# A change to a kernel

A Trainium2 kernel in raw Bass. Each change is traced through the code before it is run; then its result is given, and at the end why.

## The inputs

From the reference program:

~~~python
kernel_name = 'mk_decoder_postln_d1_seqx_r8_23e088'
~~~

The reference program's inputs, by name, type and shape:

~~~text
x: float32 [4, 256, 256]
itok_BxS_13_99985: int32 [4, 256]
ctx_2048: float32 [4, 256, 256]
L0_attn_Wq: float32 [256, 256]
L0_attn_bq: float32 [256]
L0_attn_Wk: float32 [256, 256]
L0_attn_bk: float32 [256]
L0_attn_Wv: float32 [256, 256]
L0_attn_bv: float32 [256]
L0_attn_Wo: float32 [256, 256]
L0_attn_bo: float32 [256]
L0_ffn_w_fc: float32 [1024, 256]
L0_ffn_w_proj: float32 [256, 1024]
~~~

## The kernel

This version passes the check below. Parts that the changes do not touch are left out, as marked.

~~~python
from contextlib import ExitStack
import numpy as np
import concourse.bass as bass
from concourse import mybir
F32 = mybir.dt.float32
I32 = mybir.dt.int32
U8 = mybir.dt.uint8
BF16 = mybir.dt.bfloat16
ALU = mybir.AluOpType
ACT = mybir.ActivationFunctionType
AX = mybir.AxisListType
P = 128
B, T, F = 4, 256, 256
HEADS, DH = 4, 64
E = 4
HID = 1024
ST = T // P
KT = F // P
OT = HID // P
VOCAB = 12500
PER_EXPERT = VOCAB // E
EPS = 1e-5
QBLK = 64
QMAX = 15
SHRINKS = [float(np.float32(s)) for s in np.linspace(0.4, 1.0, 16)]
NS = len(SHRINKS)
WCOLS = 2 * HID * F // P
FC_COLS = WCOLS // 2
CH = 640
CH_END = (1024, 512)
CH_MAX = max(CH, *CH_END)
NCH = B + 2
STARTS = [c * CH for c in range(B)] + [B * CH, B * CH + CH_END[0]]
WBLK = WCOLS // P
LAG = 2
RING = 3
ROUND = 1.5 * 2.0 ** 23
CANDS_A1, CANDS_M2, CANDS_M1, CANDS_E2 = 10, 11, 13, 10
FAR = 1000.0
EARLY_OT = (STARTS[-1] - FC_COLS) // F
assert STARTS[-1] + CH_END[1] == WCOLS and STARTS[-1] == FC_COLS + EARLY_OT * F and B * CH >= FC_COLS
def build_decoder(nc, x, tok, ctx_w, Wq, bq, Wk, bk, Wv, bv, Wo, bo, w_fc, w_proj, out):
    with ExitStack() as ctx:
        def sb(name, shape, dt=F32):
            return ctx.enter_context(nc.sbuf_tensor(name, shape, dt))
        def bank(name):
            return ctx.enter_context(nc.psum_tensor(name, [P, 512], F32))
        def sem(name):
            return ctx.enter_context(nc.semaphore(name))
# ... lines 50 to 57 left out
        ident = sb("ident", [P, P])
        shrink = sb("shrink", [P, NS])
        mhalf = sb("mhalf", [P, ST])
        eps_s = sb("eps_s", [P, ST])
        w_nat = sb("w_nat", [P, WCOLS])
        wT = sb("wT", [P, WBLK, P])
        wide = sb("wide", [P, B, OT * T])
        prob = wide[:, 0, :].rearrange("p (h s t) -> p h s t", h=HEADS, s=ST)
        probT = wide[:, 1, :].rearrange("p (h s t) -> p h s t", h=HEADS, s=ST)
# ... lines 67 to 93 left out
        rstd = sb("rstd", [P, 4, ST])
        base = sb("base", [P, CH_MAX // QBLK])
        amax = sb("amax", [P, CH_MAX // QBLK])
        rbase = sb("rbase", [P, CH_MAX // QBLK])
        a_n = sb("a_n", [P, CH_MAX])
        z_s = sb("z_s", [P, RING, CH_MAX], U8)
        g_s = sb("g_s", [P, RING, CH_MAX])
        e_s = sb("e_s", [P, RING, CH_MAX])
        errs = sb("errs", [P, NS, CH_MAX // QBLK])
        emin = sb("emin", [P, CH_MAX // QBLK])
        cand = sb("cand", [P, NS, CH_MAX // QBLK])
        best = sb("best", [P, CH_MAX // QBLK])
        scale = sb("scale", [P, CH_MAX // QBLK])
        rscale = sb("rscale", [P, CH_MAX // QBLK])
        t_w = sb("t_w", [P, CH_MAX])
        wq_nat = sb("wq_nat", [P, CH_MAX])
        relu_s = sb("relu_s", [P, 2, 2, T])
        r3 = sb("r3", [P, 2, ST, F])
        y_out = sb("y_out", [P, 2, ST, F])
        tr_ps, pt_ps, s0_ps, s1_ps = (bank(n) for n in ("tr_ps", "pt_ps", "s0_ps", "s1_ps"))
        a_ps, b_ps, h_ps, y_ps = (bank(n) for n in ("a_ps", "b_ps", "h_ps", "y_ps"))
        s_ps = (s0_ps, s1_ps)
        cx_ps = (h_ps, y_ps)
        f1_ps = (s0_ps, s1_ps, a_ps, b_ps)
        f2_ps = (h_ps, y_ps, tr_ps, pt_ps)
        def two(ps):
            return ps[:, :].rearrange("p (a t) -> p a t", a=2)
        per = dict(
            x_loaded=16, xT_ready=1, xT_sb=1, xb_ready=1,
            q_ready=1, q_sb=KT, k_ready=1, k_sb=KT, v_ready=1, v_sb=1,
            s_ready=HEADS, nmax_ready=HEADS, p_sb=HEADS * ST, pt_ready=HEADS, pt_sb=HEADS,
            f_ready=1, rinv_ready=1, f_sb=1, fT_ready=1, fT_sb=KT, o_ready=1, r1_ready=1,
            bst1=ST, mv1=ST, ve1=1, rstd1=1, x1_ready=ST, x1T_ready=1, x1T_sb=E,
            h_ready=1, tanh_ready=1, u_ready=1, p_ready=1, pm_ready=E, y_ready=1, r2_ready=1,
            bst2=ST, mv2=ST, ve2=1, rstd2=1, x2_ready=ST, x2T_ready=1, x2T_sb=1, x2_kept=16,
            f1_ready=OT // 2, relu_ready=OT // 2, h2_ready=OT // 2, f2_ready=1, r3_ready=1,
            bst3=ST, mv3=ST, ve3=1, rstd3=1, y_sb=ST, even_y_kept=16, odd_y_kept=16,
            amax_ready=1, base_ready=1, rbase_ready=1, ratio_ready=1, a_ready=1,
            z_ready=NS, g_ready=NS, e_ready=NS, err_ready=NS,
            emin_ready=1, ne_ready=1, cand_ready=1, best_ready=1, scale_ready=1, rscale_ready=1,
            tw_ready=1, tc_ready=1, qw_ready=1, deq_ready=1, ddq_ready=1, wq_ready=1,
            wT_ready=2, wT_sb=2,
        )
        S = {name: sem(name) for name in per}
        once = {name: sem(name) for name in (
            "wqk_loaded", "wvo_loaded", "b_loaded", "bo_loaded", "cx_loaded", "tok_loaded", "fc0_loaded", "fc1_loaded",
            "proj_loaded", "zero_ready", "ident_ready", "const_ready", "shrink_ready", "bqh_ready",
            "below_ready", "mask_ready", "cxT_ready", "cxT_sb")}
        primed = dict(r1_ready=1, x2T_sb=1, x2_kept=1, wT_ready=1, wT_sb=1,
                      wq_ready=1, relu_ready=OT // 2)
        def wait(eng, name, b, n):
            eng.wait_ge(S[name], b * per[name] + n + primed.get(name, 0))
        dve_tick = sb("dve_tick", [P, 4])
        pool_tick = sb("pool_tick", [P, NS])
        def slot(b, n):
            return n - 1 if n < 3 else 2 + b % 2
        y_kept = ("even_y_kept", "odd_y_kept")
        def width(c):
            return CH_END[c - B] if isinstance(c, int) and c >= B else CH
        def start(c):
            return STARTS[c] if isinstance(c, int) else c * CH
        def chunk(t, c):
            return t[:, bass.ds(start(c), width(c))]
        def blocks(t):
            return t.rearrange("p (n i) -> p n i", i=QBLK)
        def over(t, c):
            n = width(c) // QBLK
            return t[:, 0:n].unsqueeze(2).broadcast_to([P, n, QBLK])
        block = ctx.enter_context(nc.Block())
        @block.sync
        def _(sp):
            def load_x(b):
                sp.dma_start(x_nat[:, :, :].rearrange("p (a s) f -> p a s f", a=1),
                             x[bass.ds(b, 1), :, :].rearrange("a (s p) f -> p a s f", p=P)
                             ).then_inc(S["x_loaded"], 16)
            def reload_x(b):
                wait(sp, "xT_ready", b - 1, 1)
                wait(sp, "xb_ready", b - 1, 1)
                load_x(b)
            def keep_x2(b):
                wait(sp, "x2_ready", b, ST)
                sp.dma_start(x2_all[:, bass.ds(b, 1), :, :],
                             x2[:, :, :].rearrange("p (a s) f -> p a s f", a=1)).then_inc(S["x2_kept"], 16)
            def rows(w):
                return w.rearrange("(k p) n -> p k n", p=P)
            for name, n in primed.items():
                sp.sem_inc(S[name], n)
            load_x(0)
            half = FC_COLS // 2
            for c in range(2):
                sp.dma_start(w_nat[:, c * half:(c + 1) * half].rearrange("p (o i) -> p o i", i=F),
                             w_fc[c * HID // 2:(c + 1) * HID // 2, :].rearrange("(o p) i -> p o i", p=P)
                             ).then_inc(once[f"fc{c}_loaded"], 16)
                if c == 0:
                    sp.dma_start(wq_s[:, :, :], rows(Wq)).then_inc(once["wqk_loaded"], 16)
                    sp.dma_start(wk_s[:, :, :], rows(Wk)).then_inc(once["wqk_loaded"], 16)
                    for s, d in ((bq_s, bq), (bk_s, bk), (bv_s, bv)):
                        sp.dma_start(s[:, :], d.rearrange("(k p) -> p k", p=P), allow_slow_non_contiguous=True
                                     ).then_inc(once["b_loaded"], 16)
                    sp.dma_start(wv_s[:, :, :], rows(Wv)).then_inc(once["wvo_loaded"], 16)
                    sp.dma_start(bo_bc[:, :], bo.rearrange("(a f) -> a f", a=1).broadcast_to([P, F])
                                 ).then_inc(once["bo_loaded"], 16)
                    sp.dma_start(tok_bc[:, :], tok.rearrange("b t -> (b t)").rearrange("(a n) -> a n", a=1)
                                 .broadcast_to([P, B * T])).then_inc(once["tok_loaded"], 16)
                    sp.dma_start(cx_nat, ctx_w.rearrange("e (k p) d -> p e k d", p=P)
                                 ).then_inc(once["cx_loaded"], 16)
                    sp.dma_start(wo_s[:, :, :], rows(Wo)).then_inc(once["wvo_loaded"], 16)
            for d in range(KT):
                sp.dma_start(w_nat[:, FC_COLS:WCOLS].rearrange("p (o d j) -> p o d j", d=KT, j=P)[:, :, d, :],
                             w_proj[d * P:(d + 1) * P, :].rearrange("p (o j) -> p o j", j=P)
                             ).then_inc(once["proj_loaded"], 16)
            reload_x(1)
            with sp.Fori(0, B - 2) as b:
                reload_x(b + 2)
                keep_x2(b)
            keep_x2(B - 2)
            keep_x2(B - 1)
            with sp.Fori(0, B // 2) as i:
                for j in range(2):
                    b = i * 2 + j
                    wait(sp, "y_sb", b, ST)
                    sp.dma_start(out[bass.ds(b, 1), :, :].rearrange("a (s p) f -> p a s f", p=P),
                                 y_out[:, j:j + 1, :, :]).then_inc(S[y_kept[j]], 16)
            for j in range(2):
                wait(sp, y_kept[j], B // 2 - 1, 16)
        @block.gpsimd
        def _(pool):
            pool.memset(ident[:, :], 0.0).then_inc(once["zero_ready"], 1)
            pool.memset(mhalf[:, :], -0.5).then_inc(once["const_ready"], 1)
            pool.memset(eps_s[:, :], EPS).then_inc(once["const_ready"], 1)
            pool.wait_ge(once["zero_ready"], 1)
            pool.affine_select(out=ident[:, :], in_=ident[:, :], compare_op=ALU.not_equal, fill=1.0,
                               base=0, pattern=[[-1, P]], channel_multiplier=1).then_inc(once["ident_ready"], 1)
            pool.wait_ge(once["const_ready"], 2)
            def inv_std(b, n):
                i = slot(b, n)
                wait(pool, f"mv{n}", b, ST)
                pool.tensor_tensor(veps[:, i, :], mv[:, i, :, 1], eps_s[:, :], ALU.add).then_inc(S[f"ve{n}"], 1)
                wait(pool, f"ve{n}", b, 1)
                pool.tensor_tensor(rstd[:, i, :], veps[:, i, :], mhalf[:, :], ALU.pow
                                   ).then_inc(S[f"rstd{n}"], 1)
            def with_bias(b):
                wait(pool, "x_loaded", b, 16)
                wait(pool, "r1_ready", b, 0)
                pool.tensor_tensor(xb[:, :, :], x_nat[:, :, :],
                                   bo_bc[:, :].unsqueeze(1).broadcast_to([P, ST, F]), ALU.add
                                   ).then_inc(S["xb_ready"], 1)
            def candidates(c, k0, k1):
                for k in range(k0, k1):
                    if k == 0 or k >= RING:
                        if k == 0:
                            wait(pool, "a_ready", c, 1)
                        else:
                            wait(pool, "g_ready", c, k - RING + 1)
                        pool.tensor_tensor(pool_tick[:, k:k + 1], mhalf[:, 0:1], mhalf[:, 0:1], ALU.add)
                    pool.tensor_scalar(z_s[:, k % RING, 0:width(c)], a_n[:, 0:width(c)], -1.0 / SHRINKS[k],
                                       float(QMAX), ALU.mult, ALU.add).then_inc(S["z_ready"], 1)
            def dequantize(c, step):
                w = width(c)
                if step == 0:
                    wait(pool, "wT_ready", c, 0)
                    wait(pool, "qw_ready", c, 1)
                    pool.tensor_tensor(blocks(t_w[:, 0:w]), blocks(t_w[:, 0:w]), over(scale, c), ALU.mult
                                       ).then_inc(S["deq_ready"], 1)
                elif step == 1:
                    pool.wait_ge(once["const_ready"], 2)
                    wait(pool, "deq_ready", c, 1)
                    pool.tensor_tensor(t_w[:, 0:w], t_w[:, 0:w], chunk(w_nat, c), ALU.subtract
                                       ).then_inc(S["ddq_ready"], 1)
                else:
                    pool.wait_ge(once["const_ready"], 2)
                    wait(pool, "ddq_ready", c, 1)
                    pool.tensor_tensor(wq_nat[:, 0:w], t_w[:, 0:w], chunk(w_nat, c), ALU.add
                                       ).then_inc(S["wq_ready"], 1)
            def candidates_and_dequantize(c):
                candidates(c, 0, 3)
                dequantize(c - 1, 0)
                candidates(c, 3, 5)
                dequantize(c - 1, 1)
                candidates(c, 5, 7)
                dequantize(c - 1, 2)
            pool.wait_ge(once["bo_loaded"], 16)
            with_bias(0)
            candidates(0, 0, CANDS_A1)
            inv_std(0, 1)
            candidates(0, CANDS_A1, NS)
            with pool.Fori(0, B - 1) as b:
                with_bias(b + 1)
                candidates_and_dequantize(b + 1)
                candidates(b + 1, 7, CANDS_M2)
                inv_std(b, 2)
                candidates(b + 1, CANDS_M2, CANDS_M1)
                inv_std(b + 1, 1)
                candidates(b + 1, CANDS_M1, NS)
            candidates_and_dequantize(B)
            candidates(B, 7, CANDS_E2)
            inv_std(B - 1, 2)
            candidates(B, CANDS_E2, NS)
            candidates_and_dequantize(B + 1)
            candidates(B + 1, 7, NS)
            for b in range(B):
                inv_std(b, 3)
        @block.scalar
        def _(act):
            def absolute(c):
                wait(act, "ratio_ready", c, 1)
                act.activation(a_n[:, 0:width(c)], a_n[:, 0:width(c)], ACT.Abs).then_inc(S["a_ready"], 1)
            def squares(c, k0, k1):
                for k in range(k0, k1):
                    wait(act, "g_ready", c, k + 1)
                    if k >= RING:
                        wait(act, "err_ready", c, k - RING + 1)
                    act.activation(e_s[:, k % RING, 0:width(c)], g_s[:, k % RING, 0:width(c)], ACT.Square,
                                   bias=-QMAX * SHRINKS[k]).then_inc(S["e_ready"], 1)
            def copy_xT(b):
                wait(act, "xT_ready", b, 1)
                act.copy(xT[:, :, :], two(tr_ps)).then_inc(S["xT_sb"], 1)
            def copy_qk(b):
                wait(act, "q_ready", b, 1)
                for k in range(KT):
                    act.activation(qT[:, k, :], two(a_ps)[:, k, :], ACT.Identity, bias=bqh[:, k:k + 1],
                                   scale=0.5).then_inc(S["q_sb"], 1)
                wait(act, "k_ready", b, 1)
                for k in range(KT):
                    act.activation(kTs[:, k, :], two(b_ps)[:, k, :], ACT.Identity, bias=bk_s[:, k:k + 1]
                                   ).then_inc(S["k_sb"], 1)
            def copy_v(b):
                wait(act, "v_ready", b, 1)
                act.copy(v_s[:, :, :], two(pt_ps)).then_inc(S["v_sb"], 1)
            def exps(b, h):
                wait(act, "nmax_ready", b, h + 1)
                for s in range(ST):
                    act.activation(prob[:, h, s, :], two(s_ps[h % 2])[:, s, :], ACT.Exp,
                                   bias=nmax[:, h, s:s + 1], accum_out=rsum[:, h, s:s + 1]
                                   ).then_inc(S["p_sb"], 1)
            def copy_probT(b, h):
                wait(act, "pt_ready", b, h + 1)
                act.copy(probT[:, h, :, :], two(pt_ps)).then_inc(S["pt_sb"], 1)
            def copy_featT(b):
                wait(act, "fT_ready", b, 1)
                for k in range(KT):
                    act.activation(featT[:, k, :], two(tr_ps)[:, k, :], ACT.Identity, bias=bv_s[:, k:k + 1]
                                   ).then_inc(S["fT_sb"], 1)
            def tanh(b):
                wait(act, "h_ready", b, 1)
                act.activation(tanh_s[:, :, :], two(h_ps), ACT.Tanh, scale=0.5).then_inc(S["tanh_ready"], 1)
            def copy_x2T(b):
                wait(act, "x2T_ready", b, 1)
                act.copy(x2T[:, :, bass.ds(b * T, T)], two(tr_ps)).then_inc(S["x2T_sb"], 1)
            def copy_wT(c, i, ps):
                n = min(4, width(c) // P - 4 * i)
                at = (STARTS[c] // P if isinstance(c, int) else c * (CH // P)) + 4 * i
                wait(act, "wT_ready", c, i + 1)
                act.copy(wT[:, bass.ds(at, n), :], ps[:, 0:n * P].rearrange("p (j n) -> p j n", n=P)
                         ).then_inc(S["wT_sb"], 1)
            def copy_cxT(e):
                act.wait_ge(once["cxT_ready"], e + 1)
                act.copy(cxT[:, e, :, :], two(cx_ps[e % 2])).then_inc(once["cxT_sb"], 1)
# ... lines 352 to 376 left out
            with act.Fori(0, B - 1) as b:
# ... lines 378 to 391 left out
                exps(n, 3)
                copy_wT(b, 0, y_ps)
                squares(n, 5, 6)
                copy_probT(n, 2)
                copy_wT(b, 1, y_ps)
                squares(n, 6, 7)
                copy_probT(n, 3)
# ... lines 399 to 401 left out
                copy_x2T(b)
                squares(n, 12, NS)
            def hidden(b, between=()):
                for j in range(OT // 2):
                    wait(act, "f1_ready", b, j + 1)
                    act.activation(relu_s[:, j % 2, :, :], two(f1_ps[j]), ACT.Relu).then_inc(S["relu_ready"], 1)
                    for c, k in between[2 * j:2 * j + 1]:
                        squares(c, k, k + 1)
                    wait(act, "relu_ready", b, j + 1)
                    act.activation(h2T[:, b, 2 * j:2 * j + 2, :], relu_s[:, j % 2, :, :], ACT.Square
                                   ).then_inc(S["h2_ready"], 1)
                    for c, k in between[2 * j + 1:2 * j + 2]:
                        squares(c, k, k + 1)
            b = B - 1
            absolute(B)
            squares(B, 0, 4)
            tanh(b)
            copy_wT(b, 0, y_ps)
            copy_wT(b, 1, y_ps)
            squares(B, 4, CANDS_E2 - 1)
            hidden(0, [(B, CANDS_E2 - 1), (B, CANDS_E2)])
            copy_x2T(b)
            hidden(1, [(B, k) for k in range(CANDS_E2 + 1, CANDS_E2 + 5)])
            hidden(2, [(B, k) for k in range(CANDS_E2 + 5, NS)])
            absolute(B + 1)
            hidden(3, [(B + 1, k) for k in range(3)])
            squares(B + 1, 3, 10)
            copy_wT(B, 0, s0_ps)
            copy_wT(B, 1, s1_ps)
            squares(B + 1, 10, NS)
            copy_wT(B + 1, 0, s0_ps)
        @block.vector
        def _(dve):
            for k in range(NS):
                dve.memset(shrink[:, k:k + 1], SHRINKS[k]).then_inc(once["shrink_ready"], 1)
            def normalize_chunk(c):
                n, w = width(c) // QBLK, width(c)
                dve.tensor_reduce(amax[:, 0:n], blocks(chunk(w_nat, c)), AX.X, ALU.max,
                                  apply_absolute_value=True).then_inc(S["amax_ready"], 1)
                wait(dve, "amax_ready", c, 1)
                dve.tensor_scalar(base[:, 0:n], amax[:, 0:n], 1e-8, 1.0 / QMAX, ALU.max, ALU.mult
                                  ).then_inc(S["base_ready"], 1)
                wait(dve, "base_ready", c, 1)
                dve.reciprocal(rbase[:, 0:n], base[:, 0:n]).then_inc(S["rbase_ready"], 1)
                wait(dve, "rbase_ready", c, 1)
                dve.tensor_tensor(blocks(a_n[:, 0:w]), blocks(chunk(w_nat, c)), over(rbase, c),
                                  ALU.mult).then_inc(S["ratio_ready"], 1)
            def candidates(c, k0, k1):
                w = width(c)
                for k in range(k0, k1):
                    if k == 0:
                        wait(dve, "a_ready", c, 1)
                    wait(dve, "z_ready", c, k + 1)
                    if k >= RING:
                        wait(dve, "e_ready", c, k - RING + 1)
                    dve.scalar_tensor_tensor(g_s[:, k % RING, 0:w], z_s[:, k % RING, 0:w], SHRINKS[k],
                                             a_n[:, 0:w], ALU.mult, ALU.add).then_inc(S["g_ready"], 1)
                    if k >= LAG:
                        sum_errors(c, k - LAG)
            def sum_errors(c, k):
                n, w = width(c) // QBLK, width(c)
                wait(dve, "e_ready", c, k + 1)
                dve.tensor_reduce(errs[:, k, 0:n], blocks(e_s[:, k % RING, 0:w]), AX.X, ALU.add
                                  ).then_inc(S["err_ready"], 1)
            def choose_scale(c):
                for k in range(NS - LAG, NS):
                    sum_errors(c, k)
                n, w = width(c) // QBLK, width(c)
                wait(dve, "err_ready", c, NS)
                dve.tensor_reduce(emin[:, 0:n], errs[:, :, 0:n].rearrange("p k n -> p n k"), AX.X, ALU.min
                                  ).then_inc(S["emin_ready"], 1)
                wait(dve, "emin_ready", c, 1)
                dve.tensor_tensor(cand[:, :, 0:n], errs[:, :, 0:n],
                                  emin[:, 0:n].unsqueeze(1).broadcast_to([P, NS, n]), ALU.not_equal
                                  ).then_inc(S["ne_ready"], 1)
                wait(dve, "ne_ready", c, 1)
                dve.scalar_tensor_tensor(cand[:, :, 0:n], cand[:, :, 0:n], FAR,
                                         shrink[:, :].unsqueeze(2).broadcast_to([P, NS, n]), ALU.mult, ALU.add
                                         ).then_inc(S["cand_ready"], 1)
                wait(dve, "cand_ready", c, 1)
                dve.tensor_reduce(best[:, 0:n], cand[:, :, 0:n].rearrange("p k n -> p n k"), AX.X, ALU.min
                                  ).then_inc(S["best_ready"], 1)
                wait(dve, "best_ready", c, 1)
                dve.tensor_tensor(scale[:, 0:n], best[:, 0:n], base[:, 0:n], ALU.mult
                                  ).then_inc(S["scale_ready"], 1)
                wait(dve, "scale_ready", c, 1)
                dve.reciprocal(rscale[:, 0:n], scale[:, 0:n]).then_inc(S["rscale_ready"], 1)
            def quantize(c):
                n, w = width(c) // QBLK, width(c)
                wait(dve, "rscale_ready", c, 1)
                wait(dve, "wq_ready", c, 0)
                dve.tensor_tensor(blocks(t_w[:, 0:w]), blocks(chunk(w_nat, c)), over(rscale, c), ALU.mult
                                  ).then_inc(S["tw_ready"], 1)
                wait(dve, "tw_ready", c, 1)
                dve.tensor_scalar(t_w[:, 0:w], t_w[:, 0:w], float(QMAX), -float(QMAX), ALU.min, ALU.max
                                  ).then_inc(S["tc_ready"], 1)
                wait(dve, "tc_ready", c, 1)
                dve.tensor_scalar(t_w[:, 0:w], t_w[:, 0:w], ROUND, -ROUND, ALU.add, ALU.add
                                  ).then_inc(S["qw_ready"], 1)
            def maxima(b, h):
                wait(dve, "s_ready", b, h + 1)
                dve.tensor_reduce(nmax[:, h, :], two(s_ps[h % 2]), AX.X, ALU.max, negate=True
                                  ).then_inc(S["nmax_ready"], 1)
            def inverse_sums(b):
                wait(dve, "p_sb", b, HEADS * ST)
                dve.reciprocal(rinv[:, :, :], rsum[:, :, :]).then_inc(S["rinv_ready"], 1)
            def features(b):
                wait(dve, "f_ready", b, 1)
                wait(dve, "rinv_ready", b, 1)
                for s in range(ST):
                    ins = dve.tensor_tensor(
                        feat[:, s, :].rearrange("p (h d) -> p h d", d=DH),
                        two(a_ps)[:, s, :].rearrange("p (h d) -> p h d", d=DH),
                        rinv[:, :, s].unsqueeze(2).broadcast_to([P, HEADS, DH]), ALU.mult)
                ins.then_inc(S["f_sb"], 1)
            def statistics(b, src, n):
                for s in range(ST):
                    dve.bn_stats(bst[:, slot(b, n), s, :], src[:, s, :]).then_inc(S[f"bst{n}"], 1)
                wait(dve, f"bst{n}", b, ST)
                dve.memset(dve_tick[:, slot(b, n):slot(b, n) + 1], 0.0)
                for s in range(ST):
                    dve.bn_aggr(mv[:, slot(b, n), s, :], bst[:, slot(b, n), s, :]).then_inc(S[f"mv{n}"], 1)
            def normalized(b, dst, src, n, done):
                wait(dve, f"rstd{n}", b, 1)
                i = slot(b, n)
                for s in range(ST):
                    dve.tensor_scalar(dst[:, s, :], src[:, s, :], mv[:, i, s, 0:1], rstd[:, i, s:s + 1],
                                      ALU.subtract, ALU.mult).then_inc(S[done], 1)
            def residual1(b):
                wait(dve, "o_ready", b, 1)
                wait(dve, "xb_ready", b, 1)
                dve.tensor_tensor(r1[:, :, :], two(b_ps), xb[:, :, :], ALU.add).then_inc(S["r1_ready"], 1)
                wait(dve, "r1_ready", b, 1)
                statistics(b, r1, 1)
            def masked(dst, src, b, done):
                for e in range(E):
                    dve.tensor_tensor(dst[:, e, :, :], src,
                                      mask[:, e, bass.ds(b * T, T)].unsqueeze(1).broadcast_to([P, KT, T]),
                                      ALU.mult).then_inc(S[done], 1)
            def expert_inputs(b):
                wait(dve, "x1T_ready", b, 1)
                masked(x1T, two(tr_ps), b, "x1T_sb")
            def gate(b):
                wait(dve, "tanh_ready", b, 1)
                dve.scalar_tensor_tensor(u_s[:, :, :], tanh_s[:, :, :], 1.0, two(h_ps), ALU.add, ALU.mult
                                         ).then_inc(S["u_ready"], 1)
                wait(dve, "u_ready", b, 1)
                dve.scalar_tensor_tensor(p_s[:, :, :], u_s[:, :, :], 0.5, two(h_ps), ALU.mult, ALU.mult
                                         ).then_inc(S["p_ready"], 1)
                wait(dve, "p_ready", b, 1)
                masked(pm, p_s[:, :, :], b, "pm_ready")
            def residual2(b):
                wait(dve, "y_ready", b, 1)
                dve.tensor_tensor(r2[:, :, :], two(y_ps), x1[:, :, :], ALU.add).then_inc(S["r2_ready"], 1)
                wait(dve, "r2_ready", b, 1)
                statistics(b, r2, 2)
            def second_norm(b):
                wait(dve, "x2_kept", b, 0)
                normalized(b, x2, r2, 2, "x2_ready")
            def masks():
                dve.wait_ge(once["tok_loaded"], 16)
                for dst, op, edge in ((mask[:, 0, :], ALU.is_lt, 1), (below[:, 0, :], ALU.is_lt, 2),
                                      (below[:, 1, :], ALU.is_lt, 3), (mask[:, 3, :], ALU.is_ge, 3)):
                    dve.tensor_scalar(dst, tok_bc[:, :], float(edge * PER_EXPERT), None, op
                                      ).then_inc(once["below_ready"], 1)
                dve.wait_ge(once["below_ready"], 4)
                dve.tensor_tensor(mask[:, 1, :], below[:, 0, :], mask[:, 0, :], ALU.subtract
                                  ).then_inc(once["mask_ready"], 1)
                dve.tensor_tensor(mask[:, 2, :], below[:, 1, :], below[:, 0, :], ALU.subtract
                                  ).then_inc(once["mask_ready"], 1)
            dve.wait_ge(once["shrink_ready"], NS)
            dve.wait_ge(once["fc0_loaded"], 16)
            normalize_chunk(0)
            dve.wait_ge(once["b_loaded"], 48)
            dve.tensor_scalar(bqh[:, :], bq_s[:, :], 0.5, None, ALU.mult).then_inc(once["bqh_ready"], 1)
            candidates(0, 0, 3)
            maxima(0, 0)
# ... lines 579 to 586 left out
            candidates(0, 7, 9)
            residual1(0)
            candidates(0, 9, 10)
            normalized(0, x1, r1, 1, "x1_ready")
            candidates(0, 10, NS)
            choose_scale(0)
            dve.wait_ge(once["mask_ready"], 2)
            dve.wait_ge(once["fc1_loaded"], 16)
            dve.wait_ge(once["proj_loaded"], 32)
            with dve.Fori(0, B - 1) as b:
                n = b + 1
                normalize_chunk(n)
                quantize(b)
                expert_inputs(b)
                candidates(n, 0, 2)
                maxima(n, 0)
                maxima(n, 1)
                candidates(n, 2, 4)
                maxima(n, 2)
                candidates(n, 4, 5)
                maxima(n, 3)
                candidates(n, 5, 6)
                gate(b)
                candidates(n, 6, 9)
                inverse_sums(n)
                features(n)
                candidates(n, 9, 10)
                residual2(b)
                candidates(n, 10, 11)
                second_norm(b)
                candidates(n, 11, 12)
                residual1(n)
                candidates(n, 12, 13)
                normalized(n, x1, r1, 1, "x1_ready")
                candidates(n, 13, NS)
                choose_scale(n)
            b = B - 1
            normalize_chunk(B)
            quantize(B - 1)
            expert_inputs(b)
            candidates(B, 0, 4)
            gate(b)
            candidates(B, 4, CANDS_E2 - 1)
            residual2(b)
            candidates(B, CANDS_E2 - 1, CANDS_E2)
            second_norm(b)
            candidates(B, CANDS_E2, NS)
            choose_scale(B)
            normalize_chunk(B + 1)
            quantize(B)
            candidates(B + 1, 0, NS)
            choose_scale(B + 1)
            quantize(B + 1)
            c, w = B + 1, width(B + 1)
            wait(dve, "qw_ready", c, 1)
            dve.tensor_tensor(blocks(t_w[:, 0:w]), blocks(t_w[:, 0:w]), over(scale, c), ALU.mult
                              ).then_inc(S["deq_ready"], 1)
            wait(dve, "deq_ready", c, 1)
            dve.tensor_tensor(t_w[:, 0:w], t_w[:, 0:w], chunk(w_nat, c), ALU.subtract
                              ).then_inc(S["ddq_ready"], 1)
            wait(dve, "ddq_ready", c, 1)
            wait(dve, "wT_ready", c, 0)
            dve.tensor_tensor(wq_nat[:, 0:w], t_w[:, 0:w], chunk(w_nat, c), ALU.add
                              ).then_inc(S["wq_ready"], 1)
            def residual3(b):
                wait(dve, "f2_ready", b, 1)
                if b >= 2:
                    wait(dve, "y_sb", b - 2, ST)
                dve.tensor_tensor(r3[:, b % 2, :, :], two(f2_ps[b]), x2_all[:, b, :, :], ALU.add
                                  ).then_inc(S["r3_ready"], 1)
                wait(dve, "r3_ready", b, 1)
                statistics(b, r3[:, b % 2, :, :], 3)
            def third_norm(b):
                if b >= 2:
                    wait(dve, y_kept[b % 2], b // 2 - 1, 16)
                normalized(b, y_out[:, b % 2, :, :], r3[:, b % 2, :, :], 3, "y_sb")
# ... lines 663 to 669 left out
        def _(pe):
            def turn(ps, src, done):
                for k in range(KT):
                    for s in range(ST):
                        ins = pe.transpose(ps[:, k * T + s * P:k * T + (s + 1) * P],
                                           src[:, s, k * P:(k + 1) * P], ident[:, :])
                ins.then_inc(done, 1)
            def project(ps, wgt, src, done):
                for m in range(KT):
                    for k in range(KT):
                        ins = pe.matmul(two(ps)[:, m, :], wgt[:, k, m * P:(m + 1) * P], src[:, k, :],
                                        start=(k == 0), stop=(k == KT - 1))
                ins.then_inc(done, 1)
            def project_rows(ps, src, wgt, done):
                for s in range(ST):
                    for k in range(KT):
                        ins = pe.matmul(two(ps)[:, s, :], src[:, k, s * P:(s + 1) * P], wgt[:, k, :],
                                        start=(k == 0), stop=(k == KT - 1))
                ins.then_inc(done, 1)
            def turn_x(b):
                wait(pe, "x_loaded", b, 16)
                if not (isinstance(b, int) and b == 0):
                    wait(pe, "x2T_sb", b - 1, 0)
                turn(tr_ps, x_nat, S["xT_ready"])
            def qkv(b):
                wait(pe, "xT_sb", b, 1)
                project(a_ps, wq_s, xT, S["q_ready"])
                project(b_ps, wk_s, xT, S["k_ready"])
                if isinstance(b, int) and b == 0:
                    pe.wait_ge(once["wvo_loaded"], 32)
                project_rows(pt_ps, xT, wv_s, S["v_ready"])
            def scores(b, h):
                if h == 0:
                    wait(pe, "q_sb", b, KT)
                    wait(pe, "k_sb", b, KT)
                if h >= 2:
                    wait(pe, "p_sb", b, ST * (h - 1))
                lo = h % 2 * DH
                for s in range(ST):
                    ins = pe.matmul(two(s_ps[h % 2])[:, s, :], qT[lo:lo + DH, h // 2, s * P:(s + 1) * P],
                                    kTs[lo:lo + DH, h // 2, :], start=True, stop=True)
                ins.then_inc(S["s_ready"], 1)
            def turn_probs(b, h):
                wait(pe, "p_sb", b, ST * (h + 1))
                if h == 0:
                    wait(pe, "v_sb", b, 1)
                else:
                    wait(pe, "pt_sb", b, h)
                turn(pt_ps, prob[:, h, :, :], S["pt_ready"])
            def mix(b, h):
                wait(pe, "pt_sb", b, h + 1)
                for s in range(ST):
                    for k in range(ST):
                        ins = pe.matmul(two(a_ps)[:, s, h * DH:(h + 1) * DH],
                                        probT[:, h, k, s * P:(s + 1) * P],
                                        v_s[:, k, h * DH:(h + 1) * DH], start=(k == 0), stop=(k == ST - 1))
                if h == HEADS - 1:
                    ins.then_inc(S["f_ready"], 1)
            def turn_feat(b):
                wait(pe, "f_sb", b, 1)
                turn(tr_ps, feat, S["fT_ready"])
            def project_out(b):
                wait(pe, "fT_sb", b, KT)
                project_rows(b_ps, featT, wo_s, S["o_ready"])
            def turn_x1(b):
                wait(pe, "x1_ready", b, ST)
                turn(tr_ps, x1, S["x1T_ready"])
            def experts_in(b, m):
                for e in range(E):
                    if m == 0:
                        wait(pe, "x1T_sb", b, e + 1)
                    for k in range(KT):
                        ins = pe.matmul(two(h_ps)[:, m, :], cxT[:, e, k, m * P:(m + 1) * P],
                                        x1T[:, e, k, :], start=(e == 0 and k == 0),
                                        stop=(e == E - 1 and k == KT - 1))
                if m == KT - 1:
                    ins.then_inc(S["h_ready"], 1)
            def experts_out(b, s):
                for e in range(E):
                    if s == 0:
                        wait(pe, "pm_ready", b, e + 1)
                    for k in range(KT):
                        ins = pe.matmul(two(y_ps)[:, s, :], pm[:, e, k, s * P:(s + 1) * P],
                                        cxT[:, e, k, :], start=(e == 0 and k == 0),
                                        stop=(e == E - 1 and k == KT - 1))
                if s == ST - 1:
                    ins.then_inc(S["y_ready"], 1)
            def turn_x2(b):
                wait(pe, "x2_ready", b, ST)
                turn(tr_ps, x2, S["x2T_ready"])
            def turn_w(c, i, ps):
                n = min(4, width(c) // P - 4 * i)
                if i == 0:
                    wait(pe, "wq_ready", c, 1)
                elif ps is y_ps:
                    wait(pe, "wT_sb", c, 1)
                for j in range(n):
                    at = (4 * i + j) * P
                    ins = pe.transpose(ps[:, j * P:(j + 1) * P], wq_nat[:, at:at + P], ident[:, :])
                ins.then_inc(S["wT_ready"], 1)
            def turn_cx(e):
                if e >= 2:
                    pe.wait_ge(once["cxT_sb"], e - 1)
                turn(cx_ps[e % 2], cx_nat[:, e, :, :], once["cxT_ready"])
# ... lines 774 to 783 left out
            scores(0, 2)
            mix(0, 0)
            turn_probs(0, 1)
            scores(0, 3)
            mix(0, 1)
            turn_cx(2)
            turn_cx(3)
            turn_probs(0, 2)
            mix(0, 2)
            turn_probs(0, 3)
            mix(0, 3)
            turn_feat(0)
            project_out(0)
            pe.wait_ge(once["cxT_sb"], E)
            with pe.Fori(0, B - 1) as b:
# ... lines 799 to 806 left out
                scores(n, 2)
                scores(n, 3)
                experts_in(b, 1)
                mix(n, 0)
                turn_probs(n, 1)
                turn_w(b, 0, y_ps)
                mix(n, 1)
                turn_probs(n, 2)
                turn_w(b, 1, y_ps)
                mix(n, 2)
                turn_probs(n, 3)
                wait(pe, "wT_sb", b, 2)
                experts_out(b, 0)
                mix(n, 3)
                experts_out(b, 1)
                turn_feat(n)
                project_out(n)
                turn_x2(b)
            def mlp_in(b):
                for j in range(OT // 2):
                    wait(pe, "relu_ready", b, j + 1 - OT // 2)
                    for i in range(2):
                        o = 2 * j + i
                        for k in range(KT):
                            ins = pe.matmul(two(f1_ps[j])[:, i, :], wT[:, o * KT + k, :],
                                            x2T[:, k, b * T:(b + 1) * T], start=(k == 0), stop=(k == KT - 1))
                    ins.then_inc(S["f1_ready"], 1)
            def mlp_out(b, o0, o1):
                for s in range(ST):
                    for o in range(o0, o1):
                        if s == 0 and o % 2 == 0:
                            wait(pe, "h2_ready", b, o // 2 + 1)
                        ins = pe.matmul(f2_ps[b][:, s * F:(s + 1) * F], h2T[:, b, o, s * P:(s + 1) * P],
                                        wT[:, (OT + o) * KT:(OT + o + 1) * KT, :],
                                        start=(o == 0 and s == 0), stop=(o == OT - 1 and s == ST - 1))
                if o1 == OT:
                    ins.then_inc(S["f2_ready"], 1)
            b = B - 1
# ... lines 845 to 847 left out
            experts_in(b, 1)
            turn_w(b, 0, y_ps)
            turn_w(b, 1, y_ps)
            wait(pe, "wT_sb", b, 2)
            experts_out(b, 0)
            experts_out(b, 1)
            mlp_in(0)
            turn_x2(b)
            mlp_in(1)
            mlp_in(2)
            wait(pe, "x2T_sb", b, 1)
            mlp_in(3)
            wait(pe, "relu_ready", B - 1, OT // 2 - 3)
            turn_w(B, 0, s0_ps)
            wait(pe, "relu_ready", B - 1, OT // 2 - 2)
            turn_w(B, 1, s1_ps)
            wait(pe, "wT_sb", B, 2)
            wait(pe, "r2_ready", B - 1, 1)
            for b in range(B):
                mlp_out(b, 0, EARLY_OT)
            turn_w(B + 1, 0, s0_ps)
            wait(pe, "wT_sb", B + 1, 1)
            for b in range(B):
                mlp_out(b, EARLY_OT, OT)
_INS = ["x", "itok_BxS_13_99985", "ctx_2048", "L0_attn_Wq", "L0_attn_bq", "L0_attn_Wk", "L0_attn_bk",
        "L0_attn_Wv", "L0_attn_bv", "L0_attn_Wo", "L0_attn_bo", "L0_ffn_w_fc", "L0_ffn_w_proj"]
def kernel(**inputs):
    import concourse.bacc as bacc
    from concourse.bass_utils import run_bass_kernel_spmd
    nc = bacc.Bacc("TRN2", target_bir_lowering=False, num_devices=1)
    arrays, args = {}, []
    for name in _INS:
        a = np.ascontiguousarray(inputs[name])
        arrays[f"in_{name}_dram"] = a
        args.append(nc.dram_tensor(f"in_{name}_dram", a.shape, mybir.dt.from_np(a.dtype), kind="ExternalInput").ap())
    out = nc.dram_tensor("out_dram", (B, T, F), F32, kind="ExternalOutput").ap()
    build_decoder(nc, *args, out)
    r = run_bass_kernel_spmd(nc, [arrays], core_ids=[0])
    return r.results[0]["out_dram"]
~~~

## The check

Each version is built for the chip and then run in the instruction-level simulator with its race detector on. The run must end, and the outputs must be finite and agree with the reference within bounds. A version can fail by a data race, a semaphore race, a deadlock, NaN or inf, wrong values, a read of memory that it has not written, or a refusal by the build. The simulator fills memory that was never written with NaN and refuses most reads of bytes that still belong to an earlier tile.

## Change 1, to the kernel above

~~~diff
--- before.py
+++ after.py
@@ -27,13 +27,15 @@
 WCOLS = 2 * HID * F // P
 FC_COLS = WCOLS // 2
 CH = 640
-CH_END = (1024, 512)
+CH_END = (768, 768)
 CH_MAX = max(CH, *CH_END)
 NCH = B + 2
 STARTS = [c * CH for c in range(B)] + [B * CH, B * CH + CH_END[0]]
 WBLK = WCOLS // P
 LAG = 2
-RING = 3
+RING = 4
+BY_POOL = (3, 6, 9, 12)
+AHEAD = 2
 ROUND = 1.5 * 2.0 ** 23
 CANDS_A1, CANDS_M2, CANDS_M1, CANDS_E2 = 10, 11, 13, 10
 FAR = 1000.0
@@ -129,7 +131,8 @@
             f1_ready=OT // 2, relu_ready=OT // 2, h2_ready=OT // 2, f2_ready=1, r3_ready=1,
             bst3=ST, mv3=ST, ve3=1, rstd3=1, y_sb=ST, even_y_kept=16, odd_y_kept=16,
             amax_ready=1, base_ready=1, rbase_ready=1, ratio_ready=1, a_ready=1,
-            z_ready=NS, g_ready=NS, e_ready=NS, err_ready=NS,
+            z_ready=NS, g_ready=NS - len(BY_POOL), zs_ready=len(BY_POOL), pool_g_ready=len(BY_POOL),
+            e_ready=NS, err_ready=NS,
             emin_ready=1, ne_ready=1, cand_ready=1, best_ready=1, scale_ready=1, rscale_ready=1,
             tw_ready=1, tc_ready=1, qw_ready=1, deq_ready=1, ddq_ready=1, wq_ready=1,
             wT_ready=2, wT_sb=2,
@@ -143,6 +146,13 @@
                       wq_ready=1, relu_ready=OT // 2)
         def wait(eng, name, b, n):
             eng.wait_ge(S[name], b * per[name] + n + primed.get(name, 0))
+        def before(k):
+            return sum(j < k for j in BY_POOL)
+        def wait_for_g(eng, c, k):
+            if k in BY_POOL:
+                wait(eng, "pool_g_ready", c, before(k) + 1)
+            else:
+                wait(eng, "g_ready", c, k + 1 - before(k))
         dve_tick = sb("dve_tick", [P, 4])
         pool_tick = sb("pool_tick", [P, NS])
         def slot(b, n):
@@ -243,19 +253,33 @@
                     if k == 0 or k >= RING:
                         if k == 0:
                             wait(pool, "a_ready", c, 1)
+                        elif k - RING in BY_POOL:
+                            wait(pool, "zs_ready", c, before(k - RING) + 1)
                         else:
-                            wait(pool, "g_ready", c, k - RING + 1)
+                            wait_for_g(pool, c, k - RING)
                         pool.tensor_tensor(pool_tick[:, k:k + 1], mhalf[:, 0:1], mhalf[:, 0:1], ALU.add)
                     pool.tensor_scalar(z_s[:, k % RING, 0:width(c)], a_n[:, 0:width(c)], -1.0 / SHRINKS[k],
                                        float(QMAX), ALU.mult, ALU.add).then_inc(S["z_ready"], 1)
+                    if k - 1 in BY_POOL:
+                        add_a(c, k - 1)
+            def add_a(c, k):
+                w = width(c)
+                wait(pool, "zs_ready", c, before(k) + 1)
+                pool.tensor_tensor(g_s[:, k % RING, 0:w], g_s[:, k % RING, 0:w], a_n[:, 0:w], ALU.add
+                                   ).then_inc(S["pool_g_ready"], 1)
             def dequantize(c, step):
                 w = width(c)
                 if step == 0:
+                    pool.wait_ge(once["const_ready"], 2)
+                    wait(pool, "rscale_ready", c, 1)
+                    pool.tensor_tensor(blocks(t_w[:, 0:w]), blocks(chunk(w_nat, c)), over(rscale, c), ALU.mult
+                                       ).then_inc(S["tw_ready"], 1)
+                elif step == 1:
                     wait(pool, "wT_ready", c, 0)
                     wait(pool, "qw_ready", c, 1)
                     pool.tensor_tensor(blocks(t_w[:, 0:w]), blocks(t_w[:, 0:w]), over(scale, c), ALU.mult
                                        ).then_inc(S["deq_ready"], 1)
-                elif step == 1:
+                elif step == 2:
                     pool.wait_ge(once["const_ready"], 2)
                     wait(pool, "deq_ready", c, 1)
                     pool.tensor_tensor(t_w[:, 0:w], t_w[:, 0:w], chunk(w_nat, c), ALU.subtract
@@ -266,12 +290,15 @@
                     pool.tensor_tensor(wq_nat[:, 0:w], t_w[:, 0:w], chunk(w_nat, c), ALU.add
                                        ).then_inc(S["wq_ready"], 1)
             def candidates_and_dequantize(c):
-                candidates(c, 0, 3)
+                wait(pool, "wq_ready", c - 1, 0)
+                candidates(c, 0, 1)
                 dequantize(c - 1, 0)
-                candidates(c, 3, 5)
+                candidates(c, 1, 4)
                 dequantize(c - 1, 1)
+                candidates(c, 4, 5)
+                dequantize(c - 1, 2)
                 candidates(c, 5, 7)
-                dequantize(c - 1, 2)
+                dequantize(c - 1, 3)
             pool.wait_ge(once["bo_loaded"], 16)
             with_bias(0)
             candidates(0, 0, CANDS_A1)
@@ -299,12 +326,20 @@
                 wait(act, "ratio_ready", c, 1)
                 act.activation(a_n[:, 0:width(c)], a_n[:, 0:width(c)], ACT.Abs).then_inc(S["a_ready"], 1)
             def squares(c, k0, k1):
+                w = width(c)
                 for k in range(k0, k1):
-                    wait(act, "g_ready", c, k + 1)
+                    j = k + AHEAD
+                    if j in BY_POOL:
+                        wait(act, "z_ready", c, j + 1)
+                        if j >= RING:
+                            wait(act, "e_ready", c, j - RING + 1)
+                        act.activation(g_s[:, j % RING, 0:w], z_s[:, j % RING, 0:w], ACT.Identity,
+                                       scale=SHRINKS[j], bias=-QMAX * SHRINKS[j]).then_inc(S["zs_ready"], 1)
+                    wait_for_g(act, c, k)
                     if k >= RING:
                         wait(act, "err_ready", c, k - RING + 1)
-                    act.activation(e_s[:, k % RING, 0:width(c)], g_s[:, k % RING, 0:width(c)], ACT.Square,
-                                   bias=-QMAX * SHRINKS[k]).then_inc(S["e_ready"], 1)
+                    act.activation(e_s[:, k % RING, 0:w], g_s[:, k % RING, 0:w], ACT.Square,
+                                   bias=0.0 if k in BY_POOL else -QMAX * SHRINKS[k]).then_inc(S["e_ready"], 1)
             def copy_xT(b):
                 wait(act, "xT_ready", b, 1)
                 act.copy(xT[:, :, :], two(tr_ps)).then_inc(S["xT_sb"], 1)
@@ -451,11 +486,12 @@
                 for k in range(k0, k1):
                     if k == 0:
                         wait(dve, "a_ready", c, 1)
-                    wait(dve, "z_ready", c, k + 1)
-                    if k >= RING:
-                        wait(dve, "e_ready", c, k - RING + 1)
-                    dve.scalar_tensor_tensor(g_s[:, k % RING, 0:w], z_s[:, k % RING, 0:w], SHRINKS[k],
-                                             a_n[:, 0:w], ALU.mult, ALU.add).then_inc(S["g_ready"], 1)
+                    if k not in BY_POOL:
+                        wait(dve, "z_ready", c, k + 1)
+                        if k >= RING:
+                            wait(dve, "e_ready", c, k - RING + 1)
+                        dve.scalar_tensor_tensor(g_s[:, k % RING, 0:w], z_s[:, k % RING, 0:w], SHRINKS[k],
+                                                 a_n[:, 0:w], ALU.mult, ALU.add).then_inc(S["g_ready"], 1)
                     if k >= LAG:
                         sum_errors(c, k - LAG)
             def sum_errors(c, k):
@@ -487,11 +523,7 @@
                 wait(dve, "scale_ready", c, 1)
                 dve.reciprocal(rscale[:, 0:n], scale[:, 0:n]).then_inc(S["rscale_ready"], 1)
             def quantize(c):
-                n, w = width(c) // QBLK, width(c)
-                wait(dve, "rscale_ready", c, 1)
-                wait(dve, "wq_ready", c, 0)
-                dve.tensor_tensor(blocks(t_w[:, 0:w]), blocks(chunk(w_nat, c)), over(rscale, c), ALU.mult
-                                  ).then_inc(S["tw_ready"], 1)
+                w = width(c)
                 wait(dve, "tw_ready", c, 1)
                 dve.tensor_scalar(t_w[:, 0:w], t_w[:, 0:w], float(QMAX), -float(QMAX), ALU.min, ALU.max
                                   ).then_inc(S["tc_ready"], 1)
@@ -596,11 +628,11 @@
             with dve.Fori(0, B - 1) as b:
                 n = b + 1
                 normalize_chunk(n)
-                quantize(b)
                 expert_inputs(b)
                 candidates(n, 0, 2)
                 maxima(n, 0)
                 maxima(n, 1)
+                quantize(b)
                 candidates(n, 2, 4)
                 maxima(n, 2)
                 candidates(n, 4, 5)
@@ -622,9 +654,10 @@
                 choose_scale(n)
             b = B - 1
             normalize_chunk(B)
+            expert_inputs(b)
+            candidates(B, 0, 2)
             quantize(B - 1)
-            expert_inputs(b)
-            candidates(B, 0, 4)
+            candidates(B, 2, 4)
             gate(b)
             candidates(B, 4, CANDS_E2 - 1)
             residual2(b)
@@ -633,11 +666,16 @@
             candidates(B, CANDS_E2, NS)
             choose_scale(B)
             normalize_chunk(B + 1)
+            candidates(B + 1, 0, 2)
             quantize(B)
-            candidates(B + 1, 0, NS)
+            candidates(B + 1, 2, NS)
             choose_scale(B + 1)
-            quantize(B + 1)
             c, w = B + 1, width(B + 1)
+            wait(dve, "rscale_ready", c, 1)
+            wait(dve, "wq_ready", c, 0)
+            dve.tensor_tensor(blocks(t_w[:, 0:w]), blocks(chunk(w_nat, c)), over(rscale, c), ALU.mult
+                              ).then_inc(S["tw_ready"], 1)
+            quantize(c)
             wait(dve, "qw_ready", c, 1)
             dve.tensor_tensor(blocks(t_w[:, 0:w]), blocks(t_w[:, 0:w]), over(scale, c), ALU.mult
                               ).then_inc(S["deq_ready"], 1)
@@ -816,8 +854,8 @@
                 mix(n, 2)
                 turn_probs(n, 3)
                 wait(pe, "wT_sb", b, 2)
+                mix(n, 3)
                 experts_out(b, 0)
-                mix(n, 3)
                 experts_out(b, 1)
                 turn_feat(n)
                 project_out(n)
~~~

### Trace

1. The diff, in order.
- `CH_END` (1024, 512) becomes (768, 768): `CH_MAX`, `STARTS`, `EARLY_OT`, and every buffer of width `CH_MAX`.
- `RING` goes from 3 to 4: `z_s`, `g_s`, `e_s` slots. `BY_POOL` and `AHEAD` are new.
- `per`: `g_ready` 12, `zs_ready` 4, `pool_g_ready` 4. Helpers `before` and `wait_for_g`.
- Pool `candidates`: slot-reuse waits and `add_a`, which adds `a_n` into `g_s` in place.
- Pool `dequantize`: four steps, the first being `t_w = w_nat * rscale`. `candidates_and_dequantize` is reordered.
- ACT `squares`: an Identity activation from `z_s` to `g_s`, two candidates ahead.
- DVE `candidates` skips the `BY_POOL` ks. `quantize` loses its product and the waits on `rscale_ready` and `wq_ready`. Its calls move later.
- DVE tail: the product for chunk B+1 is written out there.
- PE: `mix(n, 3)` moves ahead of `experts_out(b, 0)`.

2. Geometry. WCOLS = 2·1024·256/128 = 4096 and FC_COLS = 2048. `STARTS` = 0, 640, 1280, 1920, 2560, 3328. `EARLY_OT` = (3328 − 2048)/256 = 5. The assert holds: 3328 + 768 = 4096, 2048 + 5·256 = 3328, 2560 ≥ 2048. `CH_MAX` falls from 1024 to 768. The three ring buffers change from 3·1024 to 4·768 elements per row, an equal count, and the rest shrink.

3. Ring slots of `z_s`. Does Pool overwrite a slot still being read? At k=4, `wait_for_g(pool, c, 0)` waits g_ready 12c+1. At k=7, slot 3 was read by ACT for candidate 3, and `wait(pool, "zs_ready", c, before(3) + 1)` waits 4c+1. At k=13, candidate 9 gives `before(9)+1` = 3. At k=15, candidate 11 gives 11+1−3 = 9, the ninth DVE increment (0,1,2,4,5,7,8,10,11). The counts agree.

4. Ring slots of `g_s`. ACT writes candidate 6 (slot 2) after `wait(act, "e_ready", c, j - RING + 1)`, e 3, so candidate 2 has been squared. For j=3 there is no such wait. Its previous reader is `squares(c-1)` at k=15. `choose_scale(c-1)` waits e 16 before `normalize_chunk(c)` raises `ratio_ready`, on which `absolute(c)` waited. Closed. Pool's in-place add waits `zs_ready`; `squares` waits `pool_g_ready`. The bias 0.0 is consistent, since Identity has already subtracted QMAX·SHRINKS.

5. Can DVE rewrite `a_n` while `add_a(c, 12)` reads it? `normalize_chunk(c+1)` follows `sum_errors(c, 12)`, which waits e 13, which follows `pool_g_ready` 4. Ordered.

6. `t_w`, `scale`, `rscale`. Step 0 overwrites `t_w` after `wait(pool, "wq_ready", c - 1, 0)`, that is value c−1+1, chunk c−2 finished. Step 0's read of `rscale` comes before tw_ready, on which DVE waits in `quantize`, before the next `choose_scale`. `scale` is read in step 1, ahead of z for k=4, which DVE awaits before its next `choose_scale`. In the tail, DVE's sixth `tw_ready` increment comes after `quantize(B)` has seen the fifth, and after wq value 6. No mixed increments.

7. Deadlock in the loop. `squares(3)` needs `add_a(3)`, placed after z 4 and so after dequantize step 1, which needs `quantize(b)`. That follows `maxima(n, 1)`, but `squares(2)` already needs g 2, issued after `maxima(n, 1)`. So the unseen ACT order has to put `copy_qk` earlier anyway. `squares(10)` now awaits z 12, behind `inv_std(b, 2)`, which needs `residual2(b)` and so `experts_out(b, 1)`. PE's moved `mix(n, 3)` needs `copy_probT(n, 3)`, printed before `squares(n, 7..)`; it needs only e up to 6, and candidate 6 comes from Pool after z 7, before `inv_std(b, 2)`. `squares(12)` needs z 13 after `inv_std(n, 1)`, hence `residual1(n)`, hence `copy_featT(n)`; `squares(n, 12, NS)` follows `copy_x2T(b)`, whose transpose PE issues after `project_out(n)`. No cycle appears. Lines 399 to 401 are left out; nothing printed forces a cycle there.

8. Chunk B. `squares(B, 0, 4)` before `tanh(b)` needs `add_a(3)`, after dequantize step 1 and `quantize(B-1)`, now ahead of `gate(b)`. Open path. `add_a(9)` follows z 10, behind `inv_std(B-1, 2)`; `squares(9)` stands in `hidden(0)`, after relu 0, and PE issues `experts_out` before `mlp_in(0)`. Open path.

9. The `mix`/`experts_out` swap: `a_ps` and `y_ps` are different banks, and `wait(pe, "wT_sb", b, 2)` stays ahead of both. The start flags of the two groups therefore cannot touch each other's written bits, which the Trainium skill's PSUM page describes as cleared per bank and quadrant.

10. Legality: Pool's new operands are all SBUF; ACT reads uint8 `z_s` and writes float32 SBUF. A non-zero immediate bias was already used by Square.

11. Who writes every block of `wT` under the new widths? `turn_w` takes `n = min(4, width(c) // P - 4 * i)`. Chunks 0 to 3 are 5 blocks each: i=0 gives 4, i=1 gives 1, covering blocks 0 to 19. Chunk B has 768/128 = 6: `turn_w(B, 0, s0_ps)` gives 4 and `turn_w(B, 1, s1_ps)` gives 2, copied to blocks 20–23 and 24–25. Chunk B+1 also has 6 blocks now, at 3328/128 = 26. The only calls are `turn_w(B + 1, 0, s0_ps)` and `copy_wT(B + 1, 0, s0_ps)`, min(4, 6) = 4, so blocks 26–29. At the old width 512 four blocks were the whole chunk.

12. Are blocks 30 and 31 written elsewhere? The ends of ACT's and PE's programs are printed, and no i=1 call for B+1 stands there. `wq_nat` columns 512 to 767 are quantized but never turned. The readers: `mlp_out(b, EARLY_OT, OT)` runs o = 5, 6, 7 and reads `wT[:, (OT + o) * KT:(OT + o + 1) * KT, :]`. For o=5 that is 26–27, for o=6 28–29, for o=7 30–31. The preceding `wait(pe, "wT_sb", B + 1, 1)` is met by the single copy, so PE does not hang; it goes on to read two blocks that no instruction wrote. `wT` is a tensor of its own, so they hold the NaN fill.

13. Weighing. The ring, the Pool route and the moved quantize trace as ordered. The missing second turn of the last chunk is certain on every schedule: at o=7 of the second `mlp_out`, PE reads never-written `wT` blocks 30–31, and NaN would then run into f2 and all outputs. The forecast is a read of unwritten memory, with NaN in the output as the form in which it may show.

Verdict before the run: it reads memory that it has not written, or goes out of bounds (chance of passing: 3 in 100).

### Result

The version read memory that it had not written, or went out of bounds.

~~~text
RuntimeError: Attempt to read data for sbuf tensor wT (id: 24) accessed memory that's uninitialized
~~~

## Trying a fix

Steps 11 and 12 found it: the uninitialized read the message reports in `wT` is of blocks 30 and 31, since `CH_END` now gives chunk B+1 six blocks. The tail must turn, copy and await a second group, as chunk B already does.

~~~diff
--- before.py
+++ after.py
@@ -466,4 +466,5 @@
             squares(B + 1, 10, NS)
             copy_wT(B + 1, 0, s0_ps)
+            copy_wT(B + 1, 1, s1_ps)
         @block.vector
         def _(dve):
@@ -905,5 +906,6 @@
                 mlp_out(b, 0, EARLY_OT)
             turn_w(B + 1, 0, s0_ps)
-            wait(pe, "wT_sb", B + 1, 1)
+            turn_w(B + 1, 1, s1_ps)
+            wait(pe, "wT_sb", B + 1, 2)
             for b in range(B):
                 mlp_out(b, EARLY_OT, OT)
~~~

The second turn fills blocks 30 and 31, and PE awaits both copies before `mlp_out`. `s1_ps` is free, because PE has already awaited chunk B's second copy. The counts fit `wT_ready=2` and `wT_sb=2`, and no later wait uses them. The remaining risk is a fault hidden behind the first: a deadlock through left-out ACT lines, or a rounding difference in the Pool route. The traced order makes either unlikely. Chance of passing: 88 in 100.

The patched version passed the check.

The pass confirms that both added blocks are written before the second `mlp_out` reads them, and that no other fault shows in the simulator; the patched version was not run on a chip. It cures the fault, adding only the turn, the copy and the waits that the missing group needs, and gives up no part of the change. Loops bounded by the number of four-block groups in `width(c)` could replace the hard-coded calls.

## Why change 1 failed

The rule comes from the check: every block read must first be written. Before the change the last chunk was 512 wide, so one call capped at four blocks covered it, and a wait for one copy covered the whole chunk. By the code a chip would be harmed too: columns 512 to 767 of the last chunk's `wq_nat` never reach `wT`, so the second product uses whatever lies there (not run).

The trace in hindsight. The forecast was right, and steps 11 and 12 decided it; the run stopped at the read itself, so no NaN reached an output. Step 7 rested in part on left-out lines of the scalar and PE loops, and step 8 on a partial walk. In the failing run PE reached the second `mlp_out`, so no deadlock stopped it before that read. The patched version passed with the ring, the Pool route, the moved quantize and the swapped PE calls unchanged, which settles in the simulator the doubts of steps 3 to 9.

To carry over. When a change resizes chunks, recount how many fixed-size pieces each chunk now needs and check that every hard-coded call and its wait count cover them all, the last chunk included.
